# A change to a kernel

A Trainium2 kernel in raw Bass. Each change is traced through the code before it is run; then its result is given, and at the end why.

## The inputs

From the reference program:

~~~python
kernel_name = 'mk_adaln_d1_jaxref_r8_f5c877'
~~~

The reference program's inputs, by name, type and shape:

~~~text
L0_attn_x: float32 [8, 256, 128]
L0_attn_Wq: float32 [16, 128, 64]
L0_attn_Wk: float32 [16, 128, 64]
L0_attn_Wv: float32 [16, 128, 64]
L0_attn_Wp: float32 [1024, 128]
L0_attn_bp: float32 [128]
L0_attn_rel_table: float32 [33, 16]
L0_ffn_Wr: float32 [128, 8]
L0_ffn_br: float32 [8]
L0_ffn_W1: float32 [8, 128, 512]
L0_ffn_b1: float32 [8, 512]
L0_ffn_W2: float32 [8, 512, 128]
L0_ffn_b2: float32 [8, 128]
L0_ffn_gamma: float32 [128]
L0_ffn_beta: float32 [128]
L0_ffn_token_mask: int32 [4, 256]
L0_c: float32 [8, 128]
L0_wmod: float32 [128, 768]
~~~

## The kernel

This version passes the check below. Parts that the changes do not touch are left out, as marked.

~~~python
import concourse.bass as bass
from concourse import mybir
from contextlib import ExitStack
def adaln_attention_moe_kernel(nc, x, Wq, Wk, Wv, Wp, bp, rel_table, Wr, br, W1, b1, W2, b2,
                               gamma, beta, c, wmod, out):
    f32 = mybir.dt.float32
    f32r = mybir.dt.float32r
    bf16 = mybir.dt.bfloat16
    i32 = mybir.dt.int32
    ALU = mybir.AluOpType
    ACT = mybir.ActivationFunctionType
    X = mybir.AxisListType.X
    B, T, C = x.shape
    H, _, D = Wq.shape
    E, _, F = W1.shape
    P = 128
    REL = 16
    NT = B * T // P
    TPB = T // P
    assert (T, C, D, H, TPB) == (256, P, 64, 16, 2)
    CAP = -(-B * T * 5 // (4 * E))
    SLOTS = E * CAP
    TRASH = SLOTS
    HG = 4
    NHG = H // HG
    GROUPS = B * NHG
    UNROLL = 2 * NHG
    FT = F // P
    EPS = 1e-5
    NEG = -1e30
    SCALE = float(D) ** -0.5
    BAND = P + T - 1
    BITS = 30
    ROUNDS = BITS // 2
    MODS = 6
    SA, CA, GA, SB, CB, GB = range(MODS)
    ctx = ExitStack()
    with ctx:
        def sb(name, shape, dt=f32, within=ctx):
            return within.enter_context(nc.sbuf_tensor(name, shape, dt))
        def sem(name):
            return ctx.enter_context(nc.semaphore(name))
        mod_dram = nc.dram_tensor("mod_dram", [B, MODS * C], f32, kind="Internal").ap()
        band_dram = nc.dram_tensor("band_dram", [H, BAND], f32, kind="Internal").ap()
        xe_dram = nc.dram_tensor("xe_dram", [SLOTS, C], f32, kind="Internal").ap()
        ye_dram = nc.dram_tensor("ye_dram", [SLOTS + 1, C], f32, kind="Internal").ap()
        ident = sb("ident", [P, P])
        xr = sb("xr", [P, NT, C])
# ... lines 49 to 59 left out
        rstd = sb("rstd", [P, NT])
        rstd_all = sb("rstd_all", [P, NT])
        NEWTON = 3
        LN2_POOL_LINKS = 2
        nwt = sb("nwt", [P, 3, NT])
# ... lines 65 to 82 left out
        HI, LO = 0, 1
        attn = ExitStack()
        A_r = sb("A_r", [P, 2, H, C], f32r, attn)
        G_r = sb("G_r", [P, 2, H, C], f32r, attn)
# ... lines 87 to 94 left out
        stats2 = sb("stats2", [P, TPB, 6], f32, attn)
        mv2 = sb("mv2", [P, TPB, 2], f32, attn)
        nw2 = sb("nw2", [P, 4, TPB], f32, attn)
        gtmp = sb("gtmp", [P, 2, TPB, C], f32, attn)
        h_cur = sb("h_cur", [P, TPB, C], f32, attn)
        hTk = sb("hTk", [P, 2, 2, T], f32r, attn)
        start = ExitStack()
        wqkv = sb("wqkv", [P, 3, H, D], f32, start)
        wqT = sb("wqT", [P, H // 2, C], f32, start)
        wkT = sb("wkT", [P, H // 2, C], f32, start)
        wmod_sb = sb("wmod_sb", [P, MODS * C], f32, start)
        modrow = sb("modrow", [B, MODS, C], f32, start)
        wvT = sb("wvT", [P, H // 2, C], f32, start)
        wp_sb = sb("wp_sb", [P, H // 2, C], f32, start)
        start.close()
        h_r = sb("h_r", [P, 2, 2, TPB, C], f32r, attn)
        hTq = sb("hTq", [P, 2, 2, T], f32r, attn)
        kT = sb("kT", [P, 2, 2, HG, T], f32r, attn)
        pT0 = sb("pT0", [P, 2, 2, HG, T], f32r, attn)
        pT1 = sb("pT1", [P, 2, 2, HG, P], f32r, attn)
        uT = sb("uT", [P, 2, 2, HG, T], f32r, attn)
        band = sb("band", [H, BAND], f32, attn)
        tabT = sb("tabT", [H, 2 * REL + 1], f32, attn)
        cT = sb("cT", [P, B], f32, attn)
        silu = sb("silu", [P, 3, B], f32, attn)
        gsign = sb("gsign", [B, 2, C], f32, attn)
        attn.close()
        w1_sb = sb("w1_sb", [P, E, F])
        w2_sb = sb("w2_sb", [P, E, FT, C])
# ... lines 124 to 128 left out
        banks = ctx.enter_context(nc.psum_tensor("banks", [P, 8, 512], f32))
        KU, SP_, TP, OB, AUX, HT0 = (0, 1), (2, 3), (4, 5), 6, 7, 2
        ld_x0 = sem("ld_x0")
        ld_x, ld_w, ld_wp, ld_c, ld_mod, ld_tab, ld_small, ld_bias, st_band = (
            sem(n) for n in ("ld_x", "ld_w", "ld_wp", "ld_c", "ld_mod", "ld_tab", "ld_small",
                             "ld_bias", "st_band"))
        ld_w1, ld_w2 = sem("ld_w1"), sem("ld_w2")
        zero_set, zero_st = sem("zero_set"), sem("zero_st")
        id_set, id_made, band_made = sem("id_set"), sem("id_made"), sem("band_made")
        const_made = sem("const_made")
        silu_exp, silu_made = sem("silu_exp"), sem("silu_made")
        mod_ready, modrow_made, st_mod, ld_mod0, ld_modr = (
            sem(n) for n in ("mod_ready", "modrow_made", "st_mod", "ld_mod0", "ld_modr"))
        wt_ready, wt_high, wt_copied = sem("wt_ready"), sem("wt_high"), sem("wt_copied")
        stats_made, hn_chain = sem("stats_made"), sem("hn_chain")
        hr_high, hr_low, hTk_high, hTq_made = sem("hr_high"), sem("hr_low"), sem("hTk_high"), sem("hTq_made")
        k_high, t_high, u_high = sem("k_high"), sem("t_high"), sem("u_high")
# ... lines 146 to 174 left out
        def both(ap):
            return ap.unsqueeze(1).to_broadcast([P, TPB, C])
        LAG_S, LAG_T, LAG_U, LAG_O = 2, 3, 4, 5
        G_IN_STEP = ((10, 11), (12, 13))
        STEPS = GROUPS + 2 * NHG + 1
        def flip(ap):
            return ap.rearrange("p (t n) -> p t n", n=P)[:, :, ::-1]
        def heads_of(q):
            return slice(q % 2 + 8 * (q // 2 % 2), q % 2 + 8 * (q // 2 % 2) + 7, 2)
        class Links:
            def __init__(self, eng, chain, base=0, alone=False):
                self.eng, self.chain, self.count, self.alone = eng, chain, base, alone
            def __call__(self, ins):
                self.count = self.count + 1
                ins.then_inc(self.chain, 1)
                self.eng.wait_ge(self.chain, reached(self.eng, self.count) if self.alone else self.count)
        def rsqrt_steps(linked, scalar_op, tensor_op, y, a, var, out_):
            for k in range(NEWTON):
                linked(tensor_op(a, y, y, op=ALU.mult))
                linked(tensor_op(a, a, var, op=ALU.mult))
                linked(scalar_op(a, a, -0.5, 1.5, op0=ALU.mult, op1=ALU.add))
                linked(tensor_op(out_ if k == NEWTON - 1 else y, a, y, op=ALU.mult))
        wait_register = {}
        def reached(eng, value):
            if not isinstance(value, int):
                if eng not in wait_register:
                    wait_register[eng] = eng.alloc_register("reached")
                eng.reg_mov(wait_register[eng], value)
                value = wait_register[eng]
            eng.wait_ge(id_made, 1)
            return value
        def pT_part(r, a, k):
            part = pT1[:, r, a, :, :] if k == 2 else pT0[:, r, a, 2 * k:2 * k + 2, :]
            return part.rearrange("p h t -> p (h t)")
        def w_at(at):
            return at // NHG
        def has(at, lag):
            return 0 <= at - lag < GROUPS
        def attention(eng, step):
            for m in range(UNROLL):
                step(m, m, m // NHG)
            with eng.Fori(1, GROUPS // UNROLL) as i:
                for j in range(UNROLL):
                    step(UNROLL * i + j, UNROLL + j, 2 * i + j // NHG)
            for m in range(GROUPS, STEPS):
                step(m, m, m // NHG)
        @block.sync
        def _(sp):
            sp.dma_start(cT[:, :], c.rearrange("b k -> k b"), allow_slow_non_contiguous=True).then_inc(ld_c, 16)
            sp.dma_start(wmod_sb[:, :], wmod).then_inc(ld_mod, 16)
            sp.dma_start(wqkv[:, 0, :, :], Wq.rearrange("h c d -> c h d")).then_inc(ld_w, 16)
            sp.dma_start(wqkv[:, 1, :, :], Wk.rearrange("h c d -> c h d")).then_inc(ld_w, 16)
            x_tiles = x.rearrange("b (t p) n -> p (b t) n", p=P)
            sp.dma_start(xr[:, TPB:, :], x_tiles[:, TPB:, :]).then_inc(ld_x, 16)
            sp.dma_start(wqkv[:, 2, :, :], Wv.rearrange("h c d -> c h d")).then_inc(ld_wp, 16)
            sp.dma_start(wp_sb[:, :, :], Wp.rearrange("(g p) n -> p g n", p=P)).then_inc(ld_wp, 16)
            sp.wait_ge(modrow_made, 1)
            sp.dma_start(mod_dram, modrow[:, :, :].rearrange("b a n -> b (a n)")).then_inc(st_mod, 16)
            sp.wait_ge(st_mod, 16)
            sp.dma_start(mod[:, 0:2, :, :].rearrange("p b a n -> p b (a n)"), mod_dram[0:2, :].partition_broadcast(P)
                         ).then_inc(ld_mod0, 16)
            sp.wait_ge(band_made, 1)
            sp.dma_start(band_dram, band[:, :]).then_inc(st_band, 16)
            sp.wait_ge(st_band, 16)
            sp.dma_start(bias_sb[:, :, :], bass.AP(band_dram.tensor, 0, [[1, P], [BAND, H], [1, T]])
                         ).then_inc(ld_bias, 16)
            sp.dma_start(mod[:, 2:, :, :].rearrange("p b a n -> p b (a n)"), mod_dram[2:, :].partition_broadcast(P)
                         ).then_inc(ld_modr, 16)
            for dst, src in ((gamma_bc, gamma), (beta_bc, beta), (br_bc, br)):
                sp.dma_start(dst[:, :], src.partition_broadcast(P)).then_inc(ld_small, 16)
            sp.dma_start(b2_bc[:, :, :], b2.partition_broadcast(P)).then_inc(ld_small, 16)
            sp.dma_start(wr_sb[:, :], Wr).then_inc(ld_small, 16)
            sp.dma_start(b1_sb[:, :, :], b1.rearrange("e (f p) -> p e f", p=P), allow_slow_non_contiguous=True).then_inc(ld_small, 16)
            sp.wait_ge(zero_set, 1)
            for q in range(4):
                sp.dma_start(xe_dram.rearrange("(p a) n -> p (a n)", p=P)[:, 640 * q:640 * q + 640], zeros[:, :]
                             ).then_inc(zero_st, 16)
            sp.dma_start(ye_dram[TRASH:TRASH + 1, :], zeros[0:1, 0:C]).then_inc(zero_st, 16)
            sp.wait_ge(lg_copied, B + 1)
            sp.dma_start(w1_sb[:, :, :], W1.rearrange("e c f -> c e f")).then_inc(ld_w1, 16)
            sp.dma_start(w2_sb[:, :, :, :], W2.rearrange("e (f p) c -> p e f c", p=P)).then_inc(ld_w2, 16)
            sp.wait_ge(scattered, 2 * NT * 16)
            for q in range(E // 2):
                sp.dma_start(xe_sb[:, q, :, :],
                             xe_dram[q * 5 * P:(q + 1) * 5 * P, :].rearrange("(t p) n -> p t n", p=P)
                             ).then_inc(ld_xe[q], 16)
            for e in range(E):
                sp.wait_ge(y_copied, 2 * e + 2)
                sp.dma_start(ye_dram[e * CAP:e * CAP + 2 * P, :].rearrange("(t p) n -> p t n", p=P),
                             y_sb[:, e % 2, 0:2, :]).then_inc(st_y[e % 2], 16)
                sp.dma_start(ye_dram[e * CAP + 2 * P:(e + 1) * CAP, :],
                             y_sb[0:CAP - 2 * P, e % 2, 2, :]).then_inc(st_y[e % 2], 16)
            for s in range(4):
                sp.wait_ge(out_made, s + 1)
                sp.dma_start(out.rearrange("b (t p) n -> p (b t) n", p=P)[:, 4 * s:4 * s + 4, :],
                             y_got[1][:, 4 * s:4 * s + 4, :]).then_inc(st_out, 16)
            sp.wait_ge(st_out, 64)
# ... lines 272 to 296 left out
                def each(ap):
                    return ap[:, 2 * b:2 * b + TPB].unsqueeze(2).to_broadcast([P, TPB, C])
# ... lines 299 to 302 left out
            def step(m, at, w):
                if at == 0:
                    pool.wait_ge(stats_made, 1)
                    pool.wait_ge(ld_mod0, 16)
                if at == 1:
                    pool.wait_ge(ld_modr, 16)
                b = w - 2
                late = w_at(at) >= 2
                links = Links(pool, ln2_pool, LN2_POOL_LINKS * b, alone=True)
                def mods(k):
                    return mod[:, bass.ds(b, 1), k, :].to_broadcast([P, TPB, C])
                if at % NHG == 2 and late:
                    xb = xr[:, bass.ds(2 * b, TPB), :]
                    pool.wait_ge(attn_made, reached(pool, b + 1))
                    links(t_(gtmp[:, 1, :, :], gtmp[:, 0, :, :], mods(GA), op=ALU.mult))
                    t_(xb, xb, gtmp[:, 1, :, :], op=ALU.add).then_inc(x2_made, 1)
                if has(at, LAG_S):
                    n, r = m - LAG_S, at % 2
                    for k, (lo, hi) in enumerate(((0, P), (P, P + T))):
                        pool.wait_ge(inv_made, reached(pool, 2 * n + k + 1))
                        part = S2[:, r, :, lo:hi]
                        t_(part, part, rowinv[:, r, HG * k:HG * k + HG].unsqueeze(2)
                           .to_broadcast([P, HG, hi - lo]), op=ALU.mult).then_inc(normed, 1)
                if at % NHG == 0 and has(at, 0):
                    pool.wait_ge(hT_copied, reached(pool, w + 1))
                    if w_at(at) >= 2:
                        pool.wait_ge(s_ready, reached(pool, 3 * (m - 5) + 3))
                    for k in (HI, LO):
                        nc.gpsimd.tensor_copy(hTq[:, w_at(at) % 2, k, :].rearrange("p (t n) -> p t n", n=P),
                                              flip(hTk[:, w_at(at) % 2, k, :].bitcast(f32))).then_inc(hTq_made, 1)
                if at < B - 1:
                    input_of(at + 1)
                if at == B - 1:
                    nc.gpsimd.memset(hn[:, NT:, :], 0.0).then_inc(hn_chain, 4)
                if at % NHG == 3 and late:
                    links.count = LN2_POOL_LINKS * b + 1
                    pool.wait_ge(h2T_ready, reached(pool, w - 1))
                    pool.wait_ge(norm2_made, reached(pool, b + 1))
                    links(t_(gtmp[:, 1, :, :], gtmp[:, 0, :, :], mods(CB), op=ALU.mult))
                    t_(h2_cur[:, :, :], gtmp[:, 1, :, :], mods(SB), op=ALU.add).then_inc(h2_made, 1)
                    pool.wait_ge(h2_made, reached(pool, b + 2))
                    nc.gpsimd.tensor_copy(hn[:, bass.ds(2 * b, TPB), :], h2_cur[:, :, :]).then_inc(h2_kept, 1)
# ... lines 345 to 363 left out
        def _(act):
            act.dma_start(xr[:, 0:TPB, :], x[0].rearrange("(t p) n -> p t n", p=P)).then_inc(ld_x0, 16)
            act.dma_start(tabT[:, :], rel_table.rearrange("r h -> h r"), allow_slow_non_contiguous=True).then_inc(ld_tab, 16)
            act.dma_start(bp_bc[:, :], bp.partition_broadcast(P)).then_inc(ld_tab, 16)
            act.wait_ge(ld_c, 16)
            nc.scalar.activation(silu[:, 0, :], cT[:, :], ACT.Exp, scale=-1.0).then_inc(silu_exp, 1)
            def weights_out(q):
                act.wait_ge(wt_ready, q + 1)
                src = banks[:, 4 + q % 4, :]
                if q < 6:
                    dst = (wqT, wkT, wvT)[q // 2][:, 4 * (q % 2):4 * (q % 2) + 4, :].rearrange("p g n -> p (g n)")
                    nc.scalar.activation(dst, src, ACT.Copy).then_inc(wt_copied, 1)
                else:
                    dst = (A_r, G_r)[(q - 6) // 4][:, HI, heads_of(q - 6), :]
                    nc.scalar.activation(dst, src.rearrange("p (g n) -> p g n", g=4), ACT.Copy,
                                         scale=SCALE if q < 10 else 1.0).then_inc(wt_high, 1)
            for q in range(10):
                weights_out(q)
            def step(m, at, w):
                def exps(ks):
                    if not has(at, LAG_S):
                        return
                    n, r = m - LAG_S, at % 2
                    for k in ks:
                        h = k % HG
                        part = S2[:, r, h, P:P + T] if k // HG else S2[:, r, h, 0:P]
                        act.wait_ge(biased, 2 * HG * n + k + 1)
                        nc.scalar.activation(part, part, ACT.Exp, scale=-1.0,
                                             bias=rowmin[:, r, k:k + 1],
                                             accum_out=rowsum[:, r, k:k + 1]).then_inc(expd, 1)
                def t_part(k):
                    if not has(at, LAG_T):
                        return
                    n, r = m - LAG_T, (at - LAG_T) % 2
                    act.wait_ge(t_ready, 3 * n + k + 1)
                    if at - LAG_T >= 2:
                        act.wait_ge(u_ready, 2 * (m - 5) + 2)
                    nc.scalar.activation(pT_part(r, HI, k), banks[:, TP[(3 * (at - LAG_T) + k) % 2], :],
                                         ACT.Copy).then_inc(t_high, 1)
                def u_part(k):
                    if not has(at, LAG_U):
                        return
                    n = m - LAG_U
                    act.wait_ge(u_ready, 2 * n + k + 1)
                    if at - LAG_U >= 2:
                        act.wait_ge(o_ready, m - 5)
                    nc.scalar.activation(uT[:, at % 2, HI, 2 * k:2 * k + 2, :].rearrange("p h t -> p (h t)"),
                                         banks[:, KU[k], :], ACT.Copy).then_inc(u_high, 1)
                exps((0, 1, 2, 3))
                u_part(0)
                exps((4, 5))
                t_part(0)
                u_part(1)
                exps((6, 7))
                t_part(1)
                t_part(2)
                if has(at, 0):
                    for k in range(2):
                        act.wait_ge(k_ready, 2 * m + k + 1)
                        if at >= 2:
                            act.wait_ge(s_ready, 3 * (m - 2) + 3)
                        nc.scalar.activation(
                            kT[:, at % 2, HI, 2 * k:2 * k + 2, :].rearrange("p h t -> p (h t)"),
                            banks[:, KU[k], :], ACT.Copy).then_inc(k_high, 1)
                if at < 2:
                    for q in G_IN_STEP[at]:
                        weights_out(q)
                if at % NHG == 0 and 2 <= w_at(at) < B + 2:
                    act.wait_ge(o_ready, m - 4)
                    nc.scalar.activation(oT[:, :].rearrange("p (t n) -> p t n", n=P),
                                         flip(banks[:, OB, 0:T]), ACT.Copy).then_inc(oT_copied, 1)
            attention(act, step)
            act.wait_ge(top_made, 1)
# ... lines 437 to 445 left out
        def _(pe):
            mm, tr = nc.tensor.matmul, nc.tensor.transpose
            pe.wait_ge(const_made, 8)
            pe.wait_ge(id_made, 1)
            def weights(q):
                for g in range(4):
                    out_ = banks[:, 4 + q % 4, g * P:(g + 1) * P]
                    if q < 6:
                        gg = 4 * (q % 2) + g
                        last = tr(out_, wqkv[:, q // 2, 2 * gg:2 * gg + 2, :].rearrange("p h d -> p (h d)"),
                                  ident[:, :])
                        continue
                    h = range(H)[heads_of(q - 6)][g]
                    lo = D * (h % 2)
                    if q < 10:
                        l, r = wkT[lo:lo + D, h // 2, :], wqT[lo:lo + D, h // 2, :]
                    else:
                        l, r = wvT[lo:lo + D, h // 2, :], wp_sb[lo:lo + D, h // 2, :]
                    last = mm(out_, l, r, start=True, stop=True)
                last.then_inc(wt_ready, 1)
            pe.wait_ge(silu_made, 1)
            pe.wait_ge(ld_mod, 16)
            for k, (lo, hi) in enumerate(((0, 512), (512, MODS * C))):
                mm(banks[0:B, k, 0:hi - lo], silu[:, 1, :], wmod_sb[:, lo:hi],
                   start=True, stop=True).then_inc(mod_ready, 1)
            pe.wait_ge(ld_w, 32)
            for q in (0, 1, 2, 3):
                weights(q)
            pe.wait_ge(ld_wp, 32)
            for q in range(4, 10):
                pe.wait_ge(wt_copied, max(q - 3, 6 if q >= 6 else 0))
                weights(q)
            pe.wait_ge(hcur_made, 1)
            for t in range(TPB):
                last = tr(banks[:, HT0, t * P:(t + 1) * P], h_cur[:, t, :], ident[:, :])
            last.then_inc(hT_ready, 1)
            def mm3(out_, l, r, start, stop):
                mm(out_, l(HI), r(HI), start=start, stop=False)
                mm(out_, l(HI), r(LO), start=False, stop=False)
                return mm(out_, l(LO), r(HI), start=False, stop=stop)
            def step(m, at, w):
# ... lines 487 to 501 left out
                def transposed(k):
                    if not has(at, LAG_T):
                        return
                    n, r = m - LAG_T, (at - LAG_T) % 2
                    if k == 0:
                        pe.wait_ge(normed, 2 * n + 2)
                    if at - LAG_T > 0 or k == 2:
                        pe.wait_ge(t_copied, 3 * n + k - 1)
                    for q in range(4):
                        if k < 2:
# ... lines 512 to 557 left out
                if has(at, LAG_O):
                    n, r, g = m - LAG_O, (at - LAG_O) % 2, (at - LAG_O) % NHG
                    if at == LAG_O:
                        pe.wait_ge(wt_copied, 14)
                    pe.wait_ge(u_copied, 2 * n + 2)
                    if g == 0 and w_at(at) >= 2:
                        pe.wait_ge(oT_copied, w - 1)
# ... lines 565 to 577 left out
                if has(at, 0):
                    if at % NHG == 0:
                        pe.wait_ge(hT_copied, w + 1)
                    if at == 0:
                        pe.wait_ge(wt_copied, 10)
                    for k in range(2):
                        if has(at, LAG_U):
                            pe.wait_ge(u_copied, 2 * (m - LAG_U) + k + 1)
# ... lines 586 to 589 left out
                                       lambda a: A_r[:, a, HG * (at % NHG) + 2 * k + j, :],
                                       lambda a: hTk[:, w_at(at) % 2, a, :], True, True)
                        last.then_inc(k_ready, 1)
                if at < 2:
                    for q in G_IN_STEP[at]:
                        pe.wait_ge(wt_copied, q - 3)
                        weights(q)
                if at % NHG == 0 and w_at(at) >= 2:
                    pe.wait_ge(h2T_copied, w - 1)
# ... lines 599 to 607 left out
            def prefix(bank, mask):
                out_ = banks[:, bank, 0:NT * E].rearrange("p (t e) -> p t e", e=E)
                last = mm(out_, before_bf[:, :], mask, start=True, stop=False)
                for t in range(NT - 1):
                    last = mm(out_[:, t + 1:, :], ones_bf[:, :],
                              mask[:, t:t + 1, :].to_broadcast([P, NT - 1 - t, E]),
                              start=False, stop=t == NT - 2)
                return last
# ... lines 616 to 621 left out
            def expert_in(q):
                pe.wait_ge(ld_xe[q], 16)
                for k in range(2):
                    if q >= 1:
                        pe.wait_ge(x_copied, 2 * (q - 1) + k + 1)
                    for t in range(4 * k, min(4 * k + 4, 5)):
                        last = tr(banks[:, k, (t % 4) * P:(t % 4 + 1) * P], xe_sb[:, q, t, :], ident[:, :])
                    last.then_inc(x_ready, 1)
# ... lines 630 to 659 left out
        def _(dve):
            v = nc.vector
            link = Links(dve, dve_chain)
            def rsqrt(linked, out_, var, n):
                y, a = nwt[:, 1, 0:n], nwt[:, 2, 0:n]
                linked(v.tensor_scalar(nwt[:, 0, 0:n], var, EPS, None, op0=ALU.add))
                linked(v.tensor_scalar(a.bitcast(i32), nwt[:, 0, 0:n].bitcast(i32), 1, None,
                                       op0=ALU.logical_shift_right))
                linked(v.tensor_scalar(y.bitcast(i32), a.bitcast(i32), -1.0, float(0x5f3759df),
                                       op0=ALU.mult, op1=ALU.add))
                rsqrt_steps(linked, v.tensor_scalar, v.tensor_tensor, y, a, nwt[:, 0, 0:n], out_)
            dve.wait_ge(silu_exp, 1)
            link(v.tensor_scalar(silu[:, 1, :], silu[:, 0, :], 1.0, None, op0=ALU.add))
            link(v.reciprocal(silu[:, 2, :], silu[:, 1, :]))
# ... lines 674 to 690 left out
            def statistics(lo, hi, out_):
                for t in range(lo, hi):
                    last = v.bn_stats(stats[:, t, :], xr[:, t, :])
                link(last)
                for t in range(lo, hi):
                    last = v.bn_aggr(mv[:, t, :], stats[:, t, :])
                link(last)
                rsqrt(link, out_, mv[:, lo:hi, 1], hi - lo)
            dve.wait_ge(ld_x0, 16)
            statistics(0, TPB, rstd_all[:, 0:TPB])
            def weight_low(q):
                dve.wait_ge(wt_high, q - 5)
                half = (A_r, G_r)[(q - 6) // 4]
                v.scalar_tensor_tensor(half[:, LO, heads_of(q - 6), :],
                                       banks[:, 4 + q % 4, :].rearrange("p (g n) -> p g n", g=4),
                                       SCALE if q < 10 else 1.0,
                                       half[:, HI, heads_of(q - 6), :].bitcast(f32),
                                       op0=ALU.mult, op1=ALU.subtract).then_inc(wt_copied, 1)
            dve.wait_ge(ld_mod0, 16)
            for t in range(TPB):
                last = v.tensor_scalar(hn[:, t, :], xr[:, t, :], mv[:, t, 0:1], rstd_all[:, t:t + 1],
                                       op0=ALU.subtract, op1=ALU.mult)
            link(last)
            link(v.tensor_tensor(hn[:, 0:TPB, :], hn[:, 0:TPB, :], both(mod[:, 0, CA, :]), op=ALU.mult))
            v.tensor_tensor(h_cur[:, :, :], hn[:, 0:TPB, :], both(mod[:, 0, SA, :]), op=ALU.add
                            ).then_inc(hcur_made, 1)
            dve.wait_ge(ld_x, 16)
            statistics(TPB, NT, rstd_all[:, TPB:])
            v.tensor_copy(rstd[:, TPB:], rstd_all[:, TPB:]).then_inc(stats_made, 1)
            for q in range(6, 10):
                weight_low(q)
            dve.wait_ge(hT_ready, 1)
            v.tensor_copy(hTk[:, 0, HI, :], banks[:, HT0, 0:T]).then_inc(hTk_high, 1)
            dve.wait_ge(hTk_high, 1)
            v.tensor_tensor(hTk[:, 0, LO, :], banks[:, HT0, 0:T], hTk[:, 0, HI, :].bitcast(f32),
                            op=ALU.subtract).then_inc(hT_copied, 1)
            def ln2_ops(b):
                mean, var, a, z = mv2[:, :, 0], nw2[:, 3, :], nw2[:, 2, :], nw2[:, 1, :]
                stt = v.scalar_tensor_tensor
                yield lambda: [v.bn_stats(stats2[:, t, :], xr[:, bass.ds(2 * b + t, 1), :]) for t in range(TPB)]
                yield lambda: [v.bn_aggr(mv2[:, t, :], stats2[:, t, :]) for t in range(TPB)]
                yield lambda: [v.tensor_scalar(var, mv2[:, :, 1], EPS, None, op0=ALU.add)]
                yield lambda: [v.tensor_scalar(a.bitcast(i32), var.bitcast(i32), 1, None,
                                               op0=ALU.logical_shift_right)]
                yield lambda: [v.tensor_scalar(z.bitcast(i32), a.bitcast(i32), -1.0, float(0x5f3759df),
                                               op0=ALU.mult, op1=ALU.add)]
                for k in range(NEWTON):
                    yield lambda k=k: [stt(a, z, 0.25 ** k, z, op0=ALU.mult, op1=ALU.mult)]
                    yield lambda: [v.tensor_tensor(a, a, var, op=ALU.mult)]
                    yield lambda: [stt(z, a, -3.0, z, op0=ALU.add, op1=ALU.mult)]
                yield lambda: [v.tensor_scalar(z, z, (-0.5) ** NEWTON, None, op0=ALU.mult)]
                yield lambda: [v.tensor_scalar(gtmp[:, 0, t, :], xr[:, bass.ds(2 * b + t, 1), :],
                                               mv2[:, t, 0:1], nw2[:, 1, t:t + 1],
                                               op0=ALU.subtract, op1=ALU.mult) for t in range(TPB)]
            LN2_OPS = 7 + 3 * NEWTON
            ln2_left = {}
            def ln2(at, w, count=1):
                if at % NHG < 2 or w_at(at) < 2:
                    return
                b, key = w - 2, at // NHG
                if key not in ln2_left:
                    ln2_left[key] = list(ln2_ops(b))
                for _ in range(count):
                    done = LN2_OPS - len(ln2_left[key])
                    if done == LN2_OPS:
                        return
                    if done == 0:
                        dve.wait_ge(x2_made, reached(dve, b + 1))
                    else:
                        dve.wait_ge(ln2_dve, reached(dve, (LN2_OPS - 1) * b + done))
                    last = ln2_left[key].pop(0)()[-1]
                    last.then_inc(norm2_made if done == LN2_OPS - 1 else ln2_dve, 1)
            def step(m, at, w):
                def bias(k):
                    if not has(at, LAG_S):
                        return
                    n, r, g = m - LAG_S, at % 2, (at - LAG_S) % NHG
                    if at - LAG_S >= 2 and k == 0:
                        dve.wait_ge(t_ready, 3 * (m - 4) + 3)
                    bank = SP_[(3 * at + k) % 2]
                    dve.wait_ge(s_ready, reached(dve, 3 * n + k + 1))
                    if k == 0:
                        parts = [(banks[:, bank, h * P:(h + 1) * P], S2[:, r, h, 0:P],
                                  bias_sb[:, HG * g + h, P:T], h) for h in range(HG)]
                    else:
                        parts = [(banks[:, bank, (h % 2) * T:(h % 2 + 1) * T], S2[:, r, h, P:P + T],
                                  bias_sb[:, HG * g + h, :], HG + h) for h in (2 * k - 2, 2 * k - 1)]
                    for src, dst, row, col in parts:
                        v.tensor_tensor_reduce(out=dst, in0=src, in1=row, scale=-1.0, scalar=3e38,
                                               op0=ALU.add, op1=ALU.min,
                                               accum_out=rowmin[:, r, col:col + 1]).then_inc(biased, 1)
                def low(dst, src, high):
                    return v.tensor_tensor(dst, src, high.bitcast(f32), op=ALU.subtract)
                def t_low(k):
                    if not has(at, LAG_T):
                        return
                    n, r = m - LAG_T, (at - LAG_T) % 2
                    dve.wait_ge(t_high, 3 * n + k + 1)
                    low(pT_part(r, LO, k), banks[:, TP[(3 * (at - LAG_T) + k) % 2], :], pT_part(r, HI, k)
                        ).then_inc(t_copied, 1)
                def u_low(k):
                    if not has(at, LAG_U):
                        return
                    dve.wait_ge(u_high, 2 * (m - LAG_U) + k + 1)
                    part = [uT[:, at % 2, a, 2 * k:2 * k + 2, :].rearrange("p h t -> p (h t)") for a in (HI, LO)]
                    low(part[LO], banks[:, KU[k], :], part[HI]).then_inc(u_copied, 1)
                def inverse(k):
                    if not has(at, LAG_S):
                        return
                    n, r, part = m - LAG_S, at % 2, slice(HG * k, HG * k + HG)
                    dve.wait_ge(expd, 2 * HG * n + HG * (k + 1))
                    v.reciprocal(rowinv[:, r, part], rowsum[:, r, part]).then_inc(inv_made, 1)
# ... lines 803 to 860 left out
                if new:
                    dve.wait_ge(hTk_high, w + 2)
                    low(hTk[:, par, LO, :], banks[:, AUX, 0:T], hTk[:, par, HI, :]).then_inc(hT_copied, 1)
                if at < 2:
                    for q in G_IN_STEP[at]:
                        weight_low(q)
                if at % NHG == 0 and w_at(at) >= 2:
                    dve.wait_ge(lg_ready, w - 1)
                    v.tensor_tensor(lg[:, bass.ds(2 * (w - 2), TPB), :],
# ... lines 870 to 876 left out
            def r(k):
                return rt[:, k, :, :]
            def tok(k):
                return rv[:, k, :]
            def tok_e(k):
                return rv[:, k, :].unsqueeze(2).to_broadcast([P, NT, E])
            def best(src, m_, oh):
                link(v.tensor_reduce(tok(m_), src, axis=X, op=ALU.max))
                link(v.tensor_tensor(r(SCORE), src, tok_e(m_), op=ALU.is_equal))
                link(v.tensor_tensor(r(TMP), r(SCORE), r(LOWFIRST), op=ALU.mult))
                link(v.tensor_reduce(tok(BEST), r(TMP), axis=X, op=ALU.max))
                link(v.tensor_tensor(r(oh), r(TMP), tok_e(BEST), op=ALU.is_equal))
# ... lines 889 to 904 left out
                def linked(ins):
                    chain[0] += 1
                    ins.then_inc(search_chain, 1)
                    dve.wait_ge(search_chain, 6 * i + chain[0])
# ... lines 909 to 999 left out
_INS = ['L0_attn_x', 'L0_attn_Wq', 'L0_attn_Wk', 'L0_attn_Wv', 'L0_attn_Wp', 'L0_attn_bp',
        'L0_attn_rel_table', 'L0_ffn_Wr', 'L0_ffn_br', 'L0_ffn_W1', 'L0_ffn_b1', 'L0_ffn_W2',
        'L0_ffn_b2', 'L0_ffn_gamma', 'L0_ffn_beta', 'L0_c', 'L0_wmod']
_OUTS = [((8, 256, 128), 'float32')]
def kernel(**inputs):
# ... lines 1005 to 1010 left out
    for name in _INS:
        a = _np.ascontiguousarray(inputs[name])
        arrays[f"in_{name}_dram"] = a
        args.append(nc.dram_tensor(f"in_{name}_dram", a.shape, _mybir.dt.from_np(a.dtype), kind="ExternalInput").ap())
    for i, (shape, dtype) in enumerate(_OUTS):
        dt = _mybir.dt.from_np(_np.dtype(dtype))
        args.append(nc.dram_tensor(f"out_{i}_dram", shape, dt, kind="ExternalOutput").ap())
# ... lines 1018 to 1022 left out
~~~

## The check

Each version is built for the chip and then run in the instruction-level simulator with its race detector on. The run must end, and the outputs must be finite and agree with the reference within bounds. A version can fail by a data race, a semaphore race, a deadlock, NaN or inf, wrong values, a read of memory that it has not written, or a refusal by the build. The simulator fills memory that was never written with NaN and refuses most reads of bytes that still belong to an earlier tile.

## Change 1, to the kernel above

~~~diff
--- before.py
+++ after.py
@@ -99,25 +99,26 @@
         h_cur = sb("h_cur", [P, TPB, C], f32, attn)
         hTk = sb("hTk", [P, 2, 2, T], f32r, attn)
         start = ExitStack()
-        wqkv = sb("wqkv", [P, 3, H, D], f32, start)
+        wqk = sb("wqk", [P, 2, H, D], f32, start)
         wqT = sb("wqT", [P, H // 2, C], f32, start)
         wkT = sb("wkT", [P, H // 2, C], f32, start)
         wmod_sb = sb("wmod_sb", [P, MODS * C], f32, start)
         modrow = sb("modrow", [B, MODS, C], f32, start)
+        gsign = sb("gsign", [B, 2, C], f32, start)
+        band = sb("band", [H, BAND], f32, start)
+        wv = sb("wv", [P, H, D], f32, start)
         wvT = sb("wvT", [P, H // 2, C], f32, start)
         wp_sb = sb("wp_sb", [P, H // 2, C], f32, start)
         start.close()
         h_r = sb("h_r", [P, 2, 2, TPB, C], f32r, attn)
         hTq = sb("hTq", [P, 2, 2, T], f32r, attn)
         kT = sb("kT", [P, 2, 2, HG, T], f32r, attn)
+        uT = sb("uT", [P, 2, 2, HG, T], f32r, attn)
         pT0 = sb("pT0", [P, 2, 2, HG, T], f32r, attn)
         pT1 = sb("pT1", [P, 2, 2, HG, P], f32r, attn)
-        uT = sb("uT", [P, 2, 2, HG, T], f32r, attn)
-        band = sb("band", [H, BAND], f32, attn)
         tabT = sb("tabT", [H, 2 * REL + 1], f32, attn)
         cT = sb("cT", [P, B], f32, attn)
         silu = sb("silu", [P, 3, B], f32, attn)
-        gsign = sb("gsign", [B, 2, C], f32, attn)
         attn.close()
         w1_sb = sb("w1_sb", [P, E, F])
         w2_sb = sb("w2_sb", [P, E, FT, C])
@@ -139,7 +140,8 @@
         silu_exp, silu_made = sem("silu_exp"), sem("silu_made")
         mod_ready, modrow_made, st_mod, ld_mod0, ld_modr = (
             sem(n) for n in ("mod_ready", "modrow_made", "st_mod", "ld_mod0", "ld_modr"))
-        wt_ready, wt_high, wt_copied = sem("wt_ready"), sem("wt_high"), sem("wt_copied")
+        wt_ready, wt_high = sem("wt_ready"), sem("wt_high")
+        wT_copied, wt_low = sem("wT_copied"), sem("wt_low")
         stats_made, hn_chain = sem("stats_made"), sem("hn_chain")
         hr_high, hr_low, hTk_high, hTq_made = sem("hr_high"), sem("hr_low"), sem("hTk_high"), sem("hTq_made")
         k_high, t_high, u_high = sem("k_high"), sem("t_high"), sem("u_high")
@@ -175,12 +177,14 @@
         def both(ap):
             return ap.unsqueeze(1).to_broadcast([P, TPB, C])
         LAG_S, LAG_T, LAG_U, LAG_O = 2, 3, 4, 5
-        G_IN_STEP = ((10, 11), (12, 13))
+        TRANSPOSES, G_IN_STEP = (0, 1, 2, 3, 8, 9), ((), (8, 9), (10, 11, 12), (13,))
+        W_BANK = (4, 5, 6, 7, 4, 5, 6, 7, 4, 5, 6, 4, 5, 6)
         STEPS = GROUPS + 2 * NHG + 1
         def flip(ap):
             return ap.rearrange("p (t n) -> p t n", n=P)[:, :, ::-1]
         def heads_of(q):
-            return slice(q % 2 + 8 * (q // 2 % 2), q % 2 + 8 * (q // 2 % 2) + 7, 2)
+            k = (q - 4) if q < 8 else (q - 10)
+            return slice(k % 2 + 8 * (k // 2), k % 2 + 8 * (k // 2) + 7, 2)
         class Links:
             def __init__(self, eng, chain, base=0, alone=False):
                 self.eng, self.chain, self.count, self.alone = eng, chain, base, alone
@@ -188,12 +192,6 @@
                 self.count = self.count + 1
                 ins.then_inc(self.chain, 1)
                 self.eng.wait_ge(self.chain, reached(self.eng, self.count) if self.alone else self.count)
-        def rsqrt_steps(linked, scalar_op, tensor_op, y, a, var, out_):
-            for k in range(NEWTON):
-                linked(tensor_op(a, y, y, op=ALU.mult))
-                linked(tensor_op(a, a, var, op=ALU.mult))
-                linked(scalar_op(a, a, -0.5, 1.5, op0=ALU.mult, op1=ALU.add))
-                linked(tensor_op(out_ if k == NEWTON - 1 else y, a, y, op=ALU.mult))
         wait_register = {}
         def reached(eng, value):
             if not isinstance(value, int):
@@ -222,22 +220,22 @@
         def _(sp):
             sp.dma_start(cT[:, :], c.rearrange("b k -> k b"), allow_slow_non_contiguous=True).then_inc(ld_c, 16)
             sp.dma_start(wmod_sb[:, :], wmod).then_inc(ld_mod, 16)
-            sp.dma_start(wqkv[:, 0, :, :], Wq.rearrange("h c d -> c h d")).then_inc(ld_w, 16)
-            sp.dma_start(wqkv[:, 1, :, :], Wk.rearrange("h c d -> c h d")).then_inc(ld_w, 16)
+            sp.dma_start(wqk[:, 0, :, :], Wq.rearrange("h c d -> c h d")).then_inc(ld_w, 16)
+            sp.dma_start(wqk[:, 1, :, :], Wk.rearrange("h c d -> c h d")).then_inc(ld_w, 16)
             x_tiles = x.rearrange("b (t p) n -> p (b t) n", p=P)
             sp.dma_start(xr[:, TPB:, :], x_tiles[:, TPB:, :]).then_inc(ld_x, 16)
-            sp.dma_start(wqkv[:, 2, :, :], Wv.rearrange("h c d -> c h d")).then_inc(ld_wp, 16)
-            sp.dma_start(wp_sb[:, :, :], Wp.rearrange("(g p) n -> p g n", p=P)).then_inc(ld_wp, 16)
             sp.wait_ge(modrow_made, 1)
             sp.dma_start(mod_dram, modrow[:, :, :].rearrange("b a n -> b (a n)")).then_inc(st_mod, 16)
+            sp.wait_ge(band_made, 1)
+            sp.dma_start(band_dram, band[:, :]).then_inc(st_band, 16)
             sp.wait_ge(st_mod, 16)
             sp.dma_start(mod[:, 0:2, :, :].rearrange("p b a n -> p b (a n)"), mod_dram[0:2, :].partition_broadcast(P)
                          ).then_inc(ld_mod0, 16)
-            sp.wait_ge(band_made, 1)
-            sp.dma_start(band_dram, band[:, :]).then_inc(st_band, 16)
             sp.wait_ge(st_band, 16)
             sp.dma_start(bias_sb[:, :, :], bass.AP(band_dram.tensor, 0, [[1, P], [BAND, H], [1, T]])
                          ).then_inc(ld_bias, 16)
+            sp.dma_start(wv[:, :, :], Wv.rearrange("h c d -> c h d")).then_inc(ld_wp, 16)
+            sp.dma_start(wp_sb[:, :, :], Wp.rearrange("(g p) n -> p g n", p=P)).then_inc(ld_wp, 16)
             sp.dma_start(mod[:, 2:, :, :].rearrange("p b a n -> p b (a n)"), mod_dram[2:, :].partition_broadcast(P)
                          ).then_inc(ld_modr, 16)
             for dst, src in ((gamma_bc, gamma), (beta_bc, beta), (br_bc, br)):
@@ -369,15 +367,15 @@
             nc.scalar.activation(silu[:, 0, :], cT[:, :], ACT.Exp, scale=-1.0).then_inc(silu_exp, 1)
             def weights_out(q):
                 act.wait_ge(wt_ready, q + 1)
-                src = banks[:, 4 + q % 4, :]
-                if q < 6:
-                    dst = (wqT, wkT, wvT)[q // 2][:, 4 * (q % 2):4 * (q % 2) + 4, :].rearrange("p g n -> p (g n)")
-                    nc.scalar.activation(dst, src, ACT.Copy).then_inc(wt_copied, 1)
+                src = banks[:, W_BANK[q], :]
+                if q in TRANSPOSES:
+                    dst = {0: wqT, 1: wkT, 4: wvT}[q // 2][:, 4 * (q % 2):4 * (q % 2) + 4, :]
+                    nc.scalar.activation(dst.rearrange("p g n -> p (g n)"), src, ACT.Copy).then_inc(wT_copied, 1)
                 else:
-                    dst = (A_r, G_r)[(q - 6) // 4][:, HI, heads_of(q - 6), :]
+                    dst = (A_r if q < 8 else G_r)[:, HI, heads_of(q), :]
                     nc.scalar.activation(dst, src.rearrange("p (g n) -> p g n", g=4), ACT.Copy,
-                                         scale=SCALE if q < 10 else 1.0).then_inc(wt_high, 1)
-            for q in range(10):
+                                         scale=SCALE if q < 8 else 1.0).then_inc(wt_high, 1)
+            for q in range(8):
                 weights_out(q)
             def step(m, at, w):
                 def exps(ks):
@@ -425,7 +423,7 @@
                         nc.scalar.activation(
                             kT[:, at % 2, HI, 2 * k:2 * k + 2, :].rearrange("p h t -> p (h t)"),
                             banks[:, KU[k], :], ACT.Copy).then_inc(k_high, 1)
-                if at < 2:
+                if at < len(G_IN_STEP):
                     for q in G_IN_STEP[at]:
                         weights_out(q)
                 if at % NHG == 0 and 2 <= w_at(at) < B + 2:
@@ -448,32 +446,33 @@
             pe.wait_ge(const_made, 8)
             pe.wait_ge(id_made, 1)
             def weights(q):
+                if q in TRANSPOSES:
+                    pe.wait_ge(*((ld_w, 16 * (q // 2 + 1)) if q < 4 else (ld_wp, 32)))
+                    if q >= 8:
+                        pe.wait_ge(wt_low, 2)
+                    w_ = wqk[:, q // 2, :, :] if q < 4 else wv[:, :, :]
+                elif q < 8:
+                    pe.wait_ge(wT_copied, 4)
+                else:
+                    pe.wait_ge(wT_copied, 6)
+                    pe.wait_ge(wt_low, 5 if q == 13 else 4)
                 for g in range(4):
-                    out_ = banks[:, 4 + q % 4, g * P:(g + 1) * P]
-                    if q < 6:
+                    out_ = banks[:, W_BANK[q], g * P:(g + 1) * P]
+                    if q in TRANSPOSES:
                         gg = 4 * (q % 2) + g
-                        last = tr(out_, wqkv[:, q // 2, 2 * gg:2 * gg + 2, :].rearrange("p h d -> p (h d)"),
-                                  ident[:, :])
+                        last = tr(out_, w_[:, 2 * gg:2 * gg + 2, :].rearrange("p h d -> p (h d)"), ident[:, :])
                         continue
-                    h = range(H)[heads_of(q - 6)][g]
+                    h = range(H)[heads_of(q)][g]
                     lo = D * (h % 2)
-                    if q < 10:
-                        l, r = wkT[lo:lo + D, h // 2, :], wqT[lo:lo + D, h // 2, :]
-                    else:
-                        l, r = wvT[lo:lo + D, h // 2, :], wp_sb[lo:lo + D, h // 2, :]
-                    last = mm(out_, l, r, start=True, stop=True)
+                    l, r = (wkT, wqT) if q < 8 else (wvT, wp_sb)
+                    last = mm(out_, l[lo:lo + D, h // 2, :], r[lo:lo + D, h // 2, :], start=True, stop=True)
                 last.then_inc(wt_ready, 1)
             pe.wait_ge(silu_made, 1)
             pe.wait_ge(ld_mod, 16)
             for k, (lo, hi) in enumerate(((0, 512), (512, MODS * C))):
                 mm(banks[0:B, k, 0:hi - lo], silu[:, 1, :], wmod_sb[:, lo:hi],
                    start=True, stop=True).then_inc(mod_ready, 1)
-            pe.wait_ge(ld_w, 32)
-            for q in (0, 1, 2, 3):
-                weights(q)
-            pe.wait_ge(ld_wp, 32)
-            for q in range(4, 10):
-                pe.wait_ge(wt_copied, max(q - 3, 6 if q >= 6 else 0))
+            for q in range(8):
                 weights(q)
             pe.wait_ge(hcur_made, 1)
             for t in range(TPB):
@@ -505,6 +504,8 @@
                     n, r = m - LAG_T, (at - LAG_T) % 2
                     if k == 0:
                         pe.wait_ge(normed, 2 * n + 2)
+                    if at == LAG_T and k < 2:
+                        pe.wait_ge(wt_low, 6 + k)
                     if at - LAG_T > 0 or k == 2:
                         pe.wait_ge(t_copied, 3 * n + k - 1)
                     for q in range(4):
@@ -558,7 +559,7 @@
                 if has(at, LAG_O):
                     n, r, g = m - LAG_O, (at - LAG_O) % 2, (at - LAG_O) % NHG
                     if at == LAG_O:
-                        pe.wait_ge(wt_copied, 14)
+                        pe.wait_ge(wt_low, 8)
                     pe.wait_ge(u_copied, 2 * n + 2)
                     if g == 0 and w_at(at) >= 2:
                         pe.wait_ge(oT_copied, w - 1)
@@ -579,7 +580,7 @@
                     if at % NHG == 0:
                         pe.wait_ge(hT_copied, w + 1)
                     if at == 0:
-                        pe.wait_ge(wt_copied, 10)
+                        pe.wait_ge(wt_low, 4)
                     for k in range(2):
                         if has(at, LAG_U):
                             pe.wait_ge(u_copied, 2 * (m - LAG_U) + k + 1)
@@ -590,9 +591,8 @@
                                        lambda a: A_r[:, a, HG * (at % NHG) + 2 * k + j, :],
                                        lambda a: hTk[:, w_at(at) % 2, a, :], True, True)
                         last.then_inc(k_ready, 1)
-                if at < 2:
+                if at < len(G_IN_STEP):
                     for q in G_IN_STEP[at]:
-                        pe.wait_ge(wt_copied, q - 3)
                         weights(q)
                 if at % NHG == 0 and w_at(at) >= 2:
                     pe.wait_ge(h2T_copied, w - 1)
@@ -660,14 +660,20 @@
         def _(dve):
             v = nc.vector
             link = Links(dve, dve_chain)
+            def rsqrt_ops(out_, z, a, var, variance):
+                stt, ts = v.scalar_tensor_tensor, v.tensor_scalar
+                yield lambda: ts(var, variance, EPS, None, op0=ALU.add)
+                yield lambda: ts(a.bitcast(i32), var.bitcast(i32), 1, None, op0=ALU.logical_shift_right)
+                yield lambda: ts(z.bitcast(i32), a.bitcast(i32), -1.0, float(0x5f3759df),
+                                 op0=ALU.mult, op1=ALU.add)
+                for k in range(NEWTON):
+                    yield lambda k=k: stt(a, z, 0.25 ** k, z, op0=ALU.mult, op1=ALU.mult)
+                    yield lambda: v.tensor_tensor(a, a, var, op=ALU.mult)
+                    yield lambda: stt(z, a, -3.0, z, op0=ALU.add, op1=ALU.mult)
+                yield lambda: ts(out_, z, (-0.5) ** NEWTON, None, op0=ALU.mult)
             def rsqrt(linked, out_, var, n):
-                y, a = nwt[:, 1, 0:n], nwt[:, 2, 0:n]
-                linked(v.tensor_scalar(nwt[:, 0, 0:n], var, EPS, None, op0=ALU.add))
-                linked(v.tensor_scalar(a.bitcast(i32), nwt[:, 0, 0:n].bitcast(i32), 1, None,
-                                       op0=ALU.logical_shift_right))
-                linked(v.tensor_scalar(y.bitcast(i32), a.bitcast(i32), -1.0, float(0x5f3759df),
-                                       op0=ALU.mult, op1=ALU.add))
-                rsqrt_steps(linked, v.tensor_scalar, v.tensor_tensor, y, a, nwt[:, 0, 0:n], out_)
+                for op in rsqrt_ops(out_, nwt[:, 1, 0:n], nwt[:, 2, 0:n], nwt[:, 0, 0:n], var):
+                    linked(op())
             dve.wait_ge(silu_exp, 1)
             link(v.tensor_scalar(silu[:, 1, :], silu[:, 0, :], 1.0, None, op0=ALU.add))
             link(v.reciprocal(silu[:, 2, :], silu[:, 1, :]))
@@ -697,15 +703,16 @@
                 link(last)
                 rsqrt(link, out_, mv[:, lo:hi, 1], hi - lo)
             dve.wait_ge(ld_x0, 16)
-            statistics(0, TPB, rstd_all[:, 0:TPB])
+            dve.wait_ge(ld_x, 16)
+            statistics(0, NT, rstd_all[:, :])
+            v.tensor_copy(rstd[:, :], rstd_all[:, :]).then_inc(stats_made, 1)
             def weight_low(q):
-                dve.wait_ge(wt_high, q - 5)
-                half = (A_r, G_r)[(q - 6) // 4]
-                v.scalar_tensor_tensor(half[:, LO, heads_of(q - 6), :],
-                                       banks[:, 4 + q % 4, :].rearrange("p (g n) -> p g n", g=4),
-                                       SCALE if q < 10 else 1.0,
-                                       half[:, HI, heads_of(q - 6), :].bitcast(f32),
-                                       op0=ALU.mult, op1=ALU.subtract).then_inc(wt_copied, 1)
+                dve.wait_ge(wt_high, q - 3 if q < 8 else q - 5)
+                half = A_r if q < 8 else G_r
+                v.scalar_tensor_tensor(half[:, LO, heads_of(q), :],
+                                       banks[:, W_BANK[q], :].rearrange("p (g n) -> p g n", g=4),
+                                       SCALE if q < 8 else 1.0, half[:, HI, heads_of(q), :].bitcast(f32),
+                                       op0=ALU.mult, op1=ALU.subtract).then_inc(wt_low, 1)
             dve.wait_ge(ld_mod0, 16)
             for t in range(TPB):
                 last = v.tensor_scalar(hn[:, t, :], xr[:, t, :], mv[:, t, 0:1], rstd_all[:, t:t + 1],
@@ -714,10 +721,7 @@
             link(v.tensor_tensor(hn[:, 0:TPB, :], hn[:, 0:TPB, :], both(mod[:, 0, CA, :]), op=ALU.mult))
             v.tensor_tensor(h_cur[:, :, :], hn[:, 0:TPB, :], both(mod[:, 0, SA, :]), op=ALU.add
                             ).then_inc(hcur_made, 1)
-            dve.wait_ge(ld_x, 16)
-            statistics(TPB, NT, rstd_all[:, TPB:])
-            v.tensor_copy(rstd[:, TPB:], rstd_all[:, TPB:]).then_inc(stats_made, 1)
-            for q in range(6, 10):
+            for q in range(4, 8):
                 weight_low(q)
             dve.wait_ge(hT_ready, 1)
             v.tensor_copy(hTk[:, 0, HI, :], banks[:, HT0, 0:T]).then_inc(hTk_high, 1)
@@ -725,23 +729,12 @@
             v.tensor_tensor(hTk[:, 0, LO, :], banks[:, HT0, 0:T], hTk[:, 0, HI, :].bitcast(f32),
                             op=ALU.subtract).then_inc(hT_copied, 1)
             def ln2_ops(b):
-                mean, var, a, z = mv2[:, :, 0], nw2[:, 3, :], nw2[:, 2, :], nw2[:, 1, :]
-                stt = v.scalar_tensor_tensor
-                yield lambda: [v.bn_stats(stats2[:, t, :], xr[:, bass.ds(2 * b + t, 1), :]) for t in range(TPB)]
-                yield lambda: [v.bn_aggr(mv2[:, t, :], stats2[:, t, :]) for t in range(TPB)]
-                yield lambda: [v.tensor_scalar(var, mv2[:, :, 1], EPS, None, op0=ALU.add)]
-                yield lambda: [v.tensor_scalar(a.bitcast(i32), var.bitcast(i32), 1, None,
-                                               op0=ALU.logical_shift_right)]
-                yield lambda: [v.tensor_scalar(z.bitcast(i32), a.bitcast(i32), -1.0, float(0x5f3759df),
-                                               op0=ALU.mult, op1=ALU.add)]
-                for k in range(NEWTON):
-                    yield lambda k=k: [stt(a, z, 0.25 ** k, z, op0=ALU.mult, op1=ALU.mult)]
-                    yield lambda: [v.tensor_tensor(a, a, var, op=ALU.mult)]
-                    yield lambda: [stt(z, a, -3.0, z, op0=ALU.add, op1=ALU.mult)]
-                yield lambda: [v.tensor_scalar(z, z, (-0.5) ** NEWTON, None, op0=ALU.mult)]
+                yield lambda: [v.bn_stats(stats2[:, t, :], xr[:, bass.ds(2 * b + t, 1), :]) for t in range(TPB)][-1]
+                yield lambda: [v.bn_aggr(mv2[:, t, :], stats2[:, t, :]) for t in range(TPB)][-1]
+                yield from rsqrt_ops(nw2[:, 1, :], nw2[:, 1, :], nw2[:, 2, :], nw2[:, 3, :], mv2[:, :, 1])
                 yield lambda: [v.tensor_scalar(gtmp[:, 0, t, :], xr[:, bass.ds(2 * b + t, 1), :],
                                                mv2[:, t, 0:1], nw2[:, 1, t:t + 1],
-                                               op0=ALU.subtract, op1=ALU.mult) for t in range(TPB)]
+                                               op0=ALU.subtract, op1=ALU.mult) for t in range(TPB)][-1]
             LN2_OPS = 7 + 3 * NEWTON
             ln2_left = {}
             def ln2(at, w, count=1):
@@ -758,7 +751,7 @@
                         dve.wait_ge(x2_made, reached(dve, b + 1))
                     else:
                         dve.wait_ge(ln2_dve, reached(dve, (LN2_OPS - 1) * b + done))
-                    last = ln2_left[key].pop(0)()[-1]
+                    last = ln2_left[key].pop(0)()
                     last.then_inc(norm2_made if done == LN2_OPS - 1 else ln2_dve, 1)
             def step(m, at, w):
                 def bias(k):
@@ -861,9 +854,10 @@
                 if new:
                     dve.wait_ge(hTk_high, w + 2)
                     low(hTk[:, par, LO, :], banks[:, AUX, 0:T], hTk[:, par, HI, :]).then_inc(hT_copied, 1)
-                if at < 2:
+                if at < len(G_IN_STEP):
                     for q in G_IN_STEP[at]:
-                        weight_low(q)
+                        if q not in TRANSPOSES:
+                            weight_low(q)
                 if at % NHG == 0 and w_at(at) >= 2:
                     dve.wait_ge(lg_ready, w - 1)
                     v.tensor_tensor(lg[:, bass.ds(2 * (w - 2), TPB), :],
~~~

### Trace

1. The diff, in order.
 - SBUF: `wqkv` splits into `wqk` and `wv`; `gsign` and `band` move into `start`; `uT` moves before `pT0`.
 - Semaphores: `wt_copied` becomes `wT_copied` and `wt_low`.
 - Constants: `TRANSPOSES`, a four-entry `G_IN_STEP`, `W_BANK`, and a new `heads_of`. `rsqrt_steps` goes.
 - sync: the band store moves before the `mod` load, and the `wv` and `wp_sb` loads move after `st_band`.
 - act: `weights_out` uses the new numbering; q 0..7 run up front.
 - PE: waits move inside `weights(q)`; there are new waits at `LAG_T`, `LAG_O` and step 0.
 - DVE: `rsqrt_ops` is added, one `statistics(0, NT, ...)` remains, `weight_low` changes, and `ln2_ops` returns single instructions.

2. Layout, in bytes from the base of `start`.
 - First set: `wqk` 0-8192, `wqT` to 12288, `wkT` to 16384, `wmod_sb` to 19456, `modrow` to 22528, `gsign` to 23552, `band` 23552 to about 25088, `wv` to about 29184, `wvT` to 33280, `wp_sb` to 37376.
 - Second set: `h_r` 0-4096, `hTq` to 8192, `kT` to 24576, `uT` to 40960, `pT0` to 57344, `pT1` to 65536.
 - `attn` loses the separate `band` and `gsign`, so its total shrinks.

3. Does step 0 destroy live weights? `kT[:, 0]` covers 8192-16384, which is `wqT` and `wkT`. Their last readers are the PE products q 4..7. ACT writes `kT` only after `k_ready`, posted by a later matmul, and the Trainium skill's TensorE page says matmuls complete in program order. `hTq` covers `wqk[:, 1]`. Pool waits `hT_copied` there, which follows `hT_ready`, which follows those transposes. Both are ordered.

4. `kT[:, 1]` covers 16384-24576.
 - HI is 16384-20480 over `wmod_sb` and part of `modrow`. The `modrow` store is closed by `sp.wait_ge(st_mod, 16)` before the load that gives `ld_mod0`, and DVE waits `ld_mod0` before `hcur_made`.
 - LO is 20480-24576. Head 3 of it lands on the first 1024 bytes of `band`. The band store is issued before the `ld_mod0` load, but `sp.wait_ge(st_band, 16)` comes after it, so `ld_mod0` does not prove the band store finished reading.
 - `ld_wp` does follow `st_band`, but PE waits for it in `weights(8)` of step 1, after step 1's `k_ready`. Pool's `ld_modr` wait is on another engine.
 - The DVE wait on `ld_bias` and the low write of `kT` are left out, so this place stays open: a possible race if that wait stands at step 2.

5. `uT` is first written at step 4: `uT[:, 0]` over the tail of `band`, `wv` and most of `wvT`, and `uT[:, 1]` at step 5 over the rest and `wp_sb`. The last reader is `weights(13)` in PE step 3, ahead of step 4's `u_ready`. The weights are safe.

6. Bank use by `W_BANK`.
 - q 4..7 reuse banks 4..7 after `pe.wait_ge(wT_copied, 4)`.
 - q 8, 9 use banks 4, 5 after `wt_low` 2, which is the lows of q 4 and q 5.
 - q 10 uses bank 6 after `wt_low` 4. q 11 and 12 use banks 4 and 5 after `wT_copied` 6.
 - q 13 uses bank 6 after `wt_low` 5, the low of q 10.
 - At step 3, `transposed(0)` enters bank 4 after `wt_low` 6 (q 11), and `transposed(1)` enters bank 5 after 7 (q 12). `OB` = 6 waits for 8.
 Every reuse has its reader's count.

7. Increment counts. ACT posts `wt_high` for q 4..7 as 1..4 and for q 10..13 as 5..8. DVE waits `q - 3` and `q - 5`, giving 1..4 and 5..8. `wT_copied` gets 4 from q 0..3, then 6 with q 8 and 9. `heads_of(4)` gives k = 0, heads 0,2,4,6; `heads_of(13)` gives k = 3, heads 9,11,13,15. All heads are covered once per matrix.

8. Can the steps deadlock? PE step 2 ends with q 10..12, needing counts finished in ACT step 1 and DVE's q 4..7. PE step 3 needs `wt_low` 6 and 7 from the end of DVE step 2, whose inputs are PE and ACT of step 2. Step 5 needs 8 from DVE step 3. No printed wait points forward.

9. `rsqrt_ops`: with y = (-0.5)^k z, `a` = 0.25^k z² var = y² var, and z(a - 3) is the next scaled value. The final factor is (-0.5)^3. Ops are 3 + 9 + 1 = 13, plus 2 and 1 in `ln2_ops` = 16, matching `LN2_OPS = 7 + 3 * NEWTON`. The last element is now returned by each lambda, so dropping `[-1]` fits. `nwt` holds NT columns, enough for n = 16.

10. `stats_made` now fires before `hcur_made`. Could Pool start `input_of(1)` while `h_cur` is still read? Pool step 0 first passes `pool.wait_ge(hT_copied, reached(pool, w + 1))`, after PE's transposes of `h_cur`. `rstd_all` is linked before the copy. No early access appears in printed lines.

11. The load waits of q 0..3. The issuer has two consecutive DMAs with no wait between:
 `sp.dma_start(wqk[:, 0, ...], Wq...).then_inc(ld_w, 16)`
 `sp.dma_start(wqk[:, 1, ...], Wk...).then_inc(ld_w, 16)`.
 PE formerly waited `ld_w` 32, the sum of both. Now q = 0 and 1 wait `16 * (0 // 2 + 1)` = 16; q = 2, 3 wait 32.
 Can 16 be reached without all of Wq? The Trainium skill's DMA page says each participating engine posts its own +1, completion is not FIFO per issuer, and with two DMAs in flight on one semaphore a wait for the first 16 can be filled by the second's early increments. For example, 15 from Wq and 1 from Wk make 16 while one engine's share of `wqk[:, 0]` is missing. The transpose of q = 0 would read it.

12. Does another wait close that? Before `weights(0)` PE passes `const_made`, `id_made`, `silu_made` and `ld_mod` 16. `ld_mod` belongs to the earlier `wmod_sb` load and says nothing of Wq. `ld_c` is likewise earlier. The wait of 32 for q = 2 comes after q = 0 and 1 are issued. Nothing closes it. The kernel elsewhere separates partial loads: `ld_x0` from `ld_x`, `ld_mod0` from `ld_modr`, and `ld_xe[q]`. `ld_wp` is waited at its full 32.

13. Ranking. The `ld_w` 16 wait is first in time and exists on every schedule: two in-flight DMAs can both meet it. The `band` overlap is later and rests partly on unseen lines. The semaphore and bank renumbering hold, and so does the arithmetic. The forecast is a semaphore race reported at PE's wait on `ld_w` for q = 0. What could spare it is a checker that treats loads of one queue as completing in order.

Verdict before the run: it fails with a semaphore race (chance of passing: 13 in 100).

### Result

The version failed with a semaphore race.

~~~text
SemaphoreRace: PE (I-1811) waits for semaphore $102 ld_w >= 16, which can be met by SP (I-54) (incremented it to 16) and also by SP (I-55) (incremented it to 32): on hardware the wait may pass after either.
~~~

## Trying a fix

Step 11 found it: PE (I-1811) waits for `ld_w` 16, which SP's Wq load (I-54) or Wk load (I-55) can complete. Each load needs its own semaphore; waiting for 32 would lose the early Wq start. The `st_band` wait also moves, closing step 4's likely `band` overlap.

~~~diff
--- before.py
+++ after.py
@@ -134,4 +134,5 @@
             sem(n) for n in ("ld_x", "ld_w", "ld_wp", "ld_c", "ld_mod", "ld_tab", "ld_small",
                              "ld_bias", "st_band"))
+        ld_wk = sem("ld_wk")
         ld_w1, ld_w2 = sem("ld_w1"), sem("ld_w2")
         zero_set, zero_st = sem("zero_set"), sem("zero_st")
@@ -222,5 +223,5 @@
             sp.dma_start(wmod_sb[:, :], wmod).then_inc(ld_mod, 16)
             sp.dma_start(wqk[:, 0, :, :], Wq.rearrange("h c d -> c h d")).then_inc(ld_w, 16)
-            sp.dma_start(wqk[:, 1, :, :], Wk.rearrange("h c d -> c h d")).then_inc(ld_w, 16)
+            sp.dma_start(wqk[:, 1, :, :], Wk.rearrange("h c d -> c h d")).then_inc(ld_wk, 16)
             x_tiles = x.rearrange("b (t p) n -> p (b t) n", p=P)
             sp.dma_start(xr[:, TPB:, :], x_tiles[:, TPB:, :]).then_inc(ld_x, 16)
@@ -230,7 +231,7 @@
             sp.dma_start(band_dram, band[:, :]).then_inc(st_band, 16)
             sp.wait_ge(st_mod, 16)
+            sp.wait_ge(st_band, 16)
             sp.dma_start(mod[:, 0:2, :, :].rearrange("p b a n -> p b (a n)"), mod_dram[0:2, :].partition_broadcast(P)
                          ).then_inc(ld_mod0, 16)
-            sp.wait_ge(st_band, 16)
             sp.dma_start(bias_sb[:, :, :], bass.AP(band_dram.tensor, 0, [[1, P], [BAND, H], [1, T]])
                          ).then_inc(ld_bias, 16)
@@ -448,5 +449,5 @@
             def weights(q):
                 if q in TRANSPOSES:
-                    pe.wait_ge(*((ld_w, 16 * (q // 2 + 1)) if q < 4 else (ld_wp, 32)))
+                    pe.wait_ge(*(((ld_w, ld_wk)[q // 2], 16) if q < 4 else (ld_wp, 32)))
                     if q >= 8:
                         pe.wait_ge(wt_low, 2)
~~~

Each of `ld_w` and `ld_wk` now has one 16-count load, and q 0 and q 2 wait for the right one. PE has passed the Wq wait before q 2. Moving the `st_band` wait adds no deadlock, since `band_made` already precedes the `ld_mod0` load; DVE's wait then covers the band store. One semaphore more is needed. The main risk is an unseen reader or writer in the new overlaps, or a left-out wait for `ld_w` 32. Chance of passing: 80 in 100.

The patched version passed the check.

The run confirms the patched version in the simulator; it was not run on a chip. The split of `ld_w` cures the fault and keeps the early start on Wq. The moved `st_band` wait rests on a guess at left-out lines, and no run tested it alone. It may add more order than needed: the `ld_mod0` load no longer overlaps the band store. Waiting for 32 on `ld_w` in `weights(0)` was the other place to mend.

## Why change 1 failed

The deciding rule is from the Trainium skill's DMA page: a DMA's engines finish independently, so two loads in flight can fill one count together, and of the waits on that count only one for the full sum proves either landed.

By that page a chip could transpose `wqk[:, 0]` while some of its partitions are still stale. This was not run on one. Before change 1, `pe.wait_ge(ld_w, 32)` protected the same two loads.

The trace in hindsight. The forecast before the first run was right, and steps 11 and 12 decided it. The recounts of steps 4, 6 and 9 agree: `kT[:, 1]` LO is 20480-24576 over `band` from 23552, `wt_low` runs to 8, and 2 + 13 + 1 = 16 ops.

Step 13's doubt about a checker that orders loads of one queue is settled by "the wait may pass after either". Step 4's `band` overlap stays open for the layout with the later `st_band` wait: the patched version moves that wait ahead of the `ld_mod0` load, so its pass does not tell whether there was a race. Step 4's reason, that `ld_mod0` does not prove that the band store finished reading, goes too far. Both DMAs are issued on the same SP queue, and within one queue of one DMA engine a later packet's write comes after an earlier packet's read. Where the `ld_mod0` load runs on every engine that the band store uses, as their outer sizes of 128 and 16 suggest, its full count also covers the store's reads, and the moved wait would not be needed for this overlap. Step 10 rested partly on the unprinted `input_of`.

To carry over. When a change splits one wait for the total of several DMAs into partial waits, check whether the DMAs sharing that semaphore are in flight together. If they are, only the full sum on that semaphore proves by its count that any one of them has landed; a partial wait needs a semaphore that the loads it does not wait for do not share.
